# A change to a kernel

A Trainium2 kernel in Tile for eight cores. Each change is traced through the code before it is run; then its result is given, and at the end why.

## The reference

~~~python
import numpy as np
import jax
import jax.numpy as jnp
def _softmax(x, axis=-1):
    return jax.nn.softmax(x, axis=axis)
def _gelu(x):
    return jax.nn.gelu(x, approximate=True)
def _silu(x):
    return jax.nn.silu(x)
def _sigmoid(x):
    return jax.nn.sigmoid(x)
def _layernorm(x, axis=-1, eps=1e-05):
    m = jnp.mean(x, axis=axis, keepdims=True)
    v = jnp.var(x, axis=axis, keepdims=True)
    return (x - m) / jnp.sqrt(v + eps)
def _scatter_add(tgt, idx, src, axis=0):
    return tgt.at[idx].add(src)
def _segment_sum(src, seg, n):
    return jax.ops.segment_sum(src, seg, n)
kernel_name = 'mk_xattn_ffn_d1_seqx_r4_a8d2b6'
def setup_float32(seed: int=0):
    np.random.seed(seed)
    _w = jnp.asarray
    def _rec_inputs():
        import jax
        import jax.numpy as jnp
        _rk = jax.random.key(0)
        x = -0.0002928 + 1 * jax.random.normal(jax.random.fold_in(_rk, 1), (16, 256, 256), jnp.float32)
        _lenS = 256 - jax.random.randint(jax.random.fold_in(_rk, 7), (16,), 0, max(1, 256 // 4) + 1, jnp.int32)
        _lenS2 = 77 - jax.random.randint(jax.random.fold_in(_rk, 8), (16,), 0, max(1, 77 // 4) + 1, jnp.int32)
        _ctx_1024P = jax.random.normal(jax.random.fold_in(_rk, 11), (16, 16, 256), jnp.float32)
        _ctx_1024c = jax.random.dirichlet(jax.random.fold_in(_rk, 511), 0.3 * jnp.ones((16,), jnp.float32), (16, 77))
        _ctx_1024t = jnp.einsum('bsk,bkd->bsd', _ctx_1024c, _ctx_1024P)
        _ctx_1024t = _ctx_1024t * jax.lax.rsqrt(jnp.mean(jnp.square(_ctx_1024t)) + 1e-12) * 0.953939
        ctx_1024 = -1.39393e-06 + 0.999914 * (_ctx_1024t + 0.3 * jax.random.normal(jax.random.fold_in(_rk, 611), (16, 77, 256), jnp.float32))
        return (x, ctx_1024)
    x, ctx_1024 = _rec_inputs()
    def _L0_xattn_setup():
        import jax, jax.numpy as jnp
        import numpy as np
        D_MODEL = 256
        H = 16
        D_K = D_MODEL // H
        key = jax.random.key(0)
        ks = jax.random.split(key, 11)
        B, S = (2, 512)
        scale = 1.0 / np.sqrt(D_MODEL)
        inp = {'q': jax.random.normal(ks[0], (B, S, D_MODEL), jnp.float32), 'k': jax.random.normal(ks[1], (B, S, D_MODEL), jnp.float32), 'v': jax.random.normal(ks[2], (B, S, D_MODEL), jnp.float32), 'w_q': jax.random.normal(ks[3], (D_MODEL, D_MODEL), jnp.float32) * scale, 'b_q': jnp.zeros((D_MODEL,), jnp.float32), 'w_k': jax.random.normal(ks[4], (D_MODEL, D_MODEL), jnp.float32) * scale, 'b_k': jnp.zeros((D_MODEL,), jnp.float32), 'w_v': jax.random.normal(ks[5], (D_MODEL, D_MODEL), jnp.float32) * scale, 'b_v': jnp.zeros((D_MODEL,), jnp.float32), 'w_o': jax.random.normal(ks[6], (D_MODEL, D_MODEL), jnp.float32) * scale, 'b_o': jnp.zeros((D_MODEL,), jnp.float32)}
        return inp
    _L0_xattn_all = _L0_xattn_setup()
    _L0_xattn_in = {k: v for k, v in _L0_xattn_all.items() if k in ('w_q', 'b_q', 'w_k', 'b_k', 'w_v', 'b_v', 'w_o', 'b_o')}
    del _L0_xattn_all
    def _L0_ffn_setup():
        import jax, jax.numpy as jnp
        import numpy as np
        NUM_EXPERTS = 8
        TOP_K = 2
        key = jax.random.key(0)
        k1, k2, k3, k4, k5 = jax.random.split(key, 5)
        B, S, D, F = (4, 512, 256, 1024)
        return {'hidden_states': jax.random.normal(k1, (B, S, D), dtype=jnp.float32), 'router_w': jax.random.normal(k2, (D, NUM_EXPERTS), dtype=jnp.float32) * 0.02, 'gate_w': jax.random.normal(k3, (NUM_EXPERTS, D, F), dtype=jnp.float32) * 0.02, 'up_w': jax.random.normal(k4, (NUM_EXPERTS, D, F), dtype=jnp.float32) * 0.02, 'down_w': jax.random.normal(k5, (NUM_EXPERTS, F, D), dtype=jnp.float32) * 0.02}
    _L0_ffn_all = _L0_ffn_setup()
    _L0_ffn_in = {k: v for k, v in _L0_ffn_all.items() if k in ('router_w', 'gate_w', 'up_w', 'down_w')}
    del _L0_ffn_all
    return {'x': x, 'ctx_1024': ctx_1024, 'L0_xattn_w_q': _L0_xattn_in['w_q'], 'L0_xattn_b_q': _L0_xattn_in['b_q'], 'L0_xattn_w_k': _L0_xattn_in['w_k'], 'L0_xattn_b_k': _L0_xattn_in['b_k'], 'L0_xattn_w_v': _L0_xattn_in['w_v'], 'L0_xattn_b_v': _L0_xattn_in['b_v'], 'L0_xattn_w_o': _L0_xattn_in['w_o'], 'L0_xattn_b_o': _L0_xattn_in['b_o'], 'L0_ffn_router_w': _L0_ffn_in['router_w'], 'L0_ffn_gate_w': _L0_ffn_in['gate_w'], 'L0_ffn_up_w': _L0_ffn_in['up_w'], 'L0_ffn_down_w': _L0_ffn_in['down_w']}
def reference_float32(x, ctx_1024, L0_xattn_w_q, L0_xattn_b_q, L0_xattn_w_k, L0_xattn_b_k, L0_xattn_w_v, L0_xattn_b_v, L0_xattn_w_o, L0_xattn_b_o, L0_ffn_router_w, L0_ffn_gate_w, L0_ffn_up_w, L0_ffn_down_w):
    import jax
    import jax.numpy as jnp
    def _L0_xattn_ref(q, k, v, w_q, b_q, w_k, b_k, w_v, b_v, w_o, b_o):
        import jax, jax.numpy as jnp
        import numpy as np
        D_MODEL = 256
        H = 16
        D_K = D_MODEL // H
        B, S, _ = q.shape
        def proj(x, w, b):
            y = jnp.einsum('bsd,ed->bse', x, w) + b
            return y.reshape(B, -1, H, D_K).transpose(0, 2, 1, 3)
        qh = proj(q, w_q, b_q)
        kh = proj(k, w_k, b_k)
        vh = proj(v, w_v, b_v)
        scores = jnp.einsum('bhqd,bhkd->bhqk', qh, kh) / jnp.sqrt(jnp.float32(D_K))
        attn = jax.nn.softmax(scores, axis=-1)
        ctx = jnp.einsum('bhqk,bhkd->bhqd', attn, vh)
        ctx = ctx.transpose(0, 2, 1, 3).reshape(B, -1, D_MODEL)
        return jnp.einsum('bsd,ed->bse', ctx, w_o) + b_o
    def _L0_ffn_ref(hidden_states, router_w, gate_w, up_w, down_w):
        import jax, jax.numpy as jnp
        import numpy as np
        NUM_EXPERTS = 8
        TOP_K = 2
        B, S, D = hidden_states.shape
        x = hidden_states.reshape(-1, D)
        T = x.shape[0]
        logits = x @ router_w
        probs = jax.nn.softmax(logits.astype(jnp.float32), axis=-1)
        top_w, top_i = jax.lax.top_k(probs, TOP_K)
        top_w = top_w.astype(x.dtype)
        cw = jnp.zeros((T, NUM_EXPERTS), dtype=x.dtype)
        cw = cw.at[jnp.arange(T)[:, None], top_i].set(top_w)
        out = jnp.zeros_like(x)
        for e in range(NUM_EXPERTS):
            h = jax.nn.silu(x @ gate_w[e]) * (x @ up_w[e])
            out = out + cw[:, e:e + 1] * (h @ down_w[e])
        return out.reshape(B, S, D)
    x = x + _L0_xattn_ref(_layernorm(x, axis=-1), ctx_1024, ctx_1024, L0_xattn_w_q, L0_xattn_b_q, L0_xattn_w_k, L0_xattn_b_k, L0_xattn_w_v, L0_xattn_b_v, L0_xattn_w_o, L0_xattn_b_o)
    x = x + _L0_ffn_ref(_layernorm(x, axis=-1), L0_ffn_router_w, L0_ffn_gate_w, L0_ffn_up_w, L0_ffn_down_w)
    return x
_drawn_inputs = setup_float32
def setup_float32(seed=0):
    import zlib
    import numpy as np
    out = dict(_drawn_inputs(seed))
    spreads = {'L0_xattn_b_q': (0.0, 0.391),
     'L0_xattn_b_k': (0.0, 0.8),
     'L0_xattn_b_v': (0.0, 0.1),
     'L0_xattn_b_o': (0.0, 0.1)}
    factors = {'L0_ffn_router_w': 8.0,
     'L0_ffn_gate_w': 7.765,
     'L0_ffn_up_w': 7.673,
     'L0_ffn_down_w': 7.684}
    for name, (base, spread) in spreads.items():
        noise = np.random.default_rng([zlib.crc32(name.encode()), seed]).standard_normal(out[name].shape)
        drawn = base * np.exp(spread * noise) if base else spread * noise
        out[name] = jnp.asarray(drawn.astype(out[name].dtype))
    for name, factor in factors.items():
        out[name] = (out[name] * factor).astype(out[name].dtype)
    return out
def setup_inputs():
    return {k: jnp.asarray(v).astype(jnp.bfloat16) for k, v in setup_float32(0).items()}
def reference(**inputs):
    out = reference_float32(**{k: v.astype(jnp.float32) for k, v in inputs.items()})
    return jax.tree.map(lambda v: v.astype(jnp.bfloat16), out)
~~~

## The kernel

This version passes the check below. Parts that the changes do not touch are left out, as marked.

~~~python
from contextlib import ExitStack
import concourse.bass as bass
from concourse import dve_ops, mybir
from concourse.libnrt import PhysicalAddress, logical_to_physical_core_id
from concourse.replica_groups import get_dma_mask_from_physical
from concourse.masks import make_identity
F32 = mybir.dt.float32
BF = mybir.dt.bfloat16
F16 = mybir.dt.float16
I32 = mybir.dt.int32
U32 = mybir.dt.uint32
AF = mybir.ActivationFunctionType
ALU = mybir.AluOpType
AX = mybir.AxisListType
ET = mybir.EngineType
P = 128
H = 16
S = 77
E = 8
NG = 3
GH = 6
BIG = 3.3e38
def input_shard_spec():
    cores = ("core_a", "core_b", "hbm")
    return {"x": (cores, None, None), "ctx_1024": (cores, None, None)}
def core_body(tc, ins, st, out_c, open_exchange, emit_out, hooks=None):
    nc = tc.nc
    const = st.enter_context(tc.tile_pool(name="const", bufs=1))
    wts = st.enter_context(tc.tile_pool(name="wts", bufs=1))
    work = st.enter_context(tc.tile_pool(name="work", bufs=2))
# ... lines 31 to 33 left out
    att = st.enter_context(tc.tile_pool(name="att", bufs=1))
    att0 = st.enter_context(tc.tile_pool(name="att0", bufs=1))
    attw = st.enter_context(tc.tile_pool(name="attw", bufs=3))
    sched = st.enter_context(ExitStack())
    sched.enter_context(tc.manual_schedule(engines={ET.PE, ET.Activation, ET.DVE, ET.Pool}))
    w_sb = {n: att0.tile([P, 2, 256], BF, name=f"w{n}_sb") for n in "kqvo"}
    def load_w(eng, n):
        eng.dma_start(out=w_sb[n][:], in_=ins[f"L0_xattn_w_{n}"][:].rearrange("(j p) d -> p j d", p=P))
    x_sb = const.tile([P, 4, 256], BF, name="x_sb")
    c_sb = att0.tile([S, 2, 256], BF, name="c_sb")
    brow = att.tile([1, 4, 288], BF, name="brow")
    rw = att.tile([P, 2, 8], BF, name="rw")
# ... lines 46 to 55 left out
    for e in range(E):
        g = wts.tile([P, 2, 1024], BF, name=f"gate{e}")
        u = wts.tile([P, 2, 1024], BF, name=f"up{e}")
        d = wts.tile([P, 8, 256], BF, name=f"down{e}")
# ... lines 60 to 65 left out
    km_i = att.tile([P, GH], I32, name="km_i")
    nc.gpsimd.iota(km_i[:], pattern=[[-1, GH]], base=0, channel_multiplier=1)
    idb = const.tile([P, P], BF, name="idb")
    make_identity(nc, idb[:])
    mxp = [att0.tile([P, NG, 2, P], BF, name=f"mxp{b}") for b in range(2)]
    nc.gpsimd.memset(mxp[0][:].bitcast(U32), 0)
    hm_i = att.tile([P, 8], I32, name="hm_i")
    nc.gpsimd.iota(hm_i[:], pattern=[[-16, 8]], base=0, channel_multiplier=1)
    nc.gpsimd.memset(brow[:, :, 256:288], 0.0)
    for j, n in ((1, "k"), (0, "q"), (2, "v"), (3, "o")):
        nc.gpsimd.dma_start(out=brow[:, j, 0:256], in_=ins[f"L0_xattn_b_{n}"][:].unsqueeze(0))
    v_aug = att0.tile([S, 2, H, 17], F16, name="v_aug")
    nc.gpsimd.memset(v_aug[:, :, :, 16:17], 1.0)
    junk = att0.tile([P, 512], BF, name="junk")
    nc.vector.memset(junk[:], 0.0)
    kmask = att.tile([P, GH], F32, name="kmask")
    nc.vector.tensor_scalar(kmask[:], km_i[:], 96.0, -1.0, ALU.is_equal, ALU.mult)
    kbd = att0.tile([P, NG, 2, GH, S], F16, name="kbd")
    for i in range(GH):
        rows = kbd[96:128, :, :, i, :].rearrange("p g b k -> p (g b) k")
        zeros = junk[96:128, 0 : 2 * NG * S].rearrange("p (g k) -> p g k", k=S)
        if i < 4:
            nc.vector.tensor_scalar(rows, zeros, kmask[96:128, i : i + 1], None, ALU.add)
        else:
            nc.scalar.activation(rows, zeros, AF.Identity, bias=kmask[96:128, i : i + 1])
    idh = const.tile([P, P], F16, name="idh")
    nc.scalar.copy(idh[:], idb[:])
    ones_row = const.tile([1, P], BF, name="ones_row")
    nc.vector.memset(ones_row[:], 1.0)
    nhalf = const.tile([P, 4], F32, name="nhalf")
    nc.vector.memset(nhalf[:], -0.5)
    hm_a = att.tile([P, 8], F32, name="hm_a")
    nc.vector.tensor_scalar(hm_a[:], hm_i[:], 0.0, None, ALU.is_ge)
    hmask = att.tile([P, 8], F32, name="hmask")
    nc.vector.scalar_tensor_tensor(hmask[:], hm_i[:], 15.5, hm_a[:], ALU.is_lt, ALU.mult)
    ones_m = att.tile([P, P], BF, name="ones_m")
    tri = att.tile([P, P], BF, name="tri")
    iota_i = att0.tile([P, 512], I32, name="iota_i")
    iota0 = const.tile([P, 512], F16, name="iota0")
    iota1 = const.tile([P, 256], F16, name="iota1")
    iota8 = const.tile([P, 8], F32, name="iota8")
    tok_i = const.tile([P, 2], I32, name="tok_i")
    ebase = const.tile([P, 2, 8], F32, name="ebase")
    yT_e = [const.tile([P, 2, 256], BF, name=f"yT_e{j}") for j in range(3)]
    yT = [const.tile([P, 2, 768], BF, name=f"yT{b}") for b in range(2)]
    meta = [const.tile([P, 2, 2, 2], F16, name=f"meta{b}") for b in range(2)]
    meta7 = [const.tile([P, 2, 2], F16, name=f"meta7{b}") for b in range(2)]
    h = [const.tile([P, 8, 256], BF, name=f"h{j}") for j in range(2)]
    def late_constants():
        nc.gpsimd.memset(ones_m[:], 1.0)
        nc.gpsimd.affine_select(
            out=tri[:], in_=ones_m[:], pattern=[[1, P]], compare_op=ALU.is_gt, fill=0.0, base=0,
            channel_multiplier=-1,
        )
        nc.gpsimd.iota(iota_i[:], pattern=[[1, 512]], base=0, channel_multiplier=0)
        nc.gpsimd.tensor_copy(iota8[:], iota_i[:, 0:8])
        nc.gpsimd.tensor_copy(iota0[:], iota_i[:])
        nc.gpsimd.tensor_scalar(iota1[:], iota0[:, 0:256], 1.0, None, ALU.add)
        nc.gpsimd.memset(ebase[:], 2.718281828459045)
    def later_constants():
        nc.gpsimd.iota(tok_i[:], pattern=[[P, 2]], base=0, channel_multiplier=1)
        for b in range(2):
            for k in range(2):
                nc.gpsimd.tensor_copy(meta[b][:, k, :, 0], tok_i[:])
            nc.gpsimd.tensor_copy(meta7[b][:, :, 0], tok_i[:])
        nc.gpsimd.memset(h[1][:].bitcast(U32), 0)
        for t in yT_e:
            nc.gpsimd.memset(t[:].bitcast(U32), 0)
        for b in range(2):
            nc.gpsimd.memset(yT[b][:, :, 256:512].bitcast(U32), 0)
    x2h = const.tile([P, 4, 256], F16, name="x2h")
    xn2b = const.tile([P, 4, 256], BF, name="xn2b")
    top = const.tile([P, 4, 8], F32, name="top")
    tix = const.tile([P, 4, 8], U32, name="tix")
    def halves(shape, dtype, name):
        return [const.tile(shape, dtype, name=f"{name}{b}") for b in range(2)]
    pos1 = halves([P, 2, 8], F32, "pos1")
    gp = halves([P, 2, 8], F32, "gp")
    gk = halves([P, 2, 2], F32, "gk")
    cnt = halves([1, 20], I32, "cnt")
    thr = halves([1, 1], F32, "thr")
    bases = halves([1, 8], I32, "bases")
    w7 = halves([P, 2, 2], F32, "w7")
    sel = halves([P, 3, 8], BF, "sel")
    eq = halves([P, 2, 2, 8], F32, "eq")
    base = halves([P, 8], F32, "base")
    sh = halves([P, 2, 8], F32, "sh")
    ex = halves([P, 2, 8], F32, "ex")
    sm = halves([P, 2, 1], F32, "sm")
    mv1 = att.tile([P, 4, 2], F32, name="mv1")
    rstd1 = att.tile([P, 4], F32, name="rstd1")
    mv2 = const.tile([P, 4, 2], F32, name="mv2")
    rstd2 = const.tile([P, 4], F32, name="rstd2")
    def ln_sums(src, b):
        stats = work.tile([P, 2, 6], F32, name="stats")
        for j in range(2):
            nc.vector.bn_stats(stats[:, j, :], src[:, 2 * b + j, :])
        return stats
    def ln_stats(src, b, mv, rstd, stats=None):
        stats = stats or ln_sums(src, b)
        cs = slice(2 * b, 2 * b + 2)
        for j in range(2):
            nc.vector.bn_aggr(mv[:, 2 * b + j, :], stats[:, j, :])
        nc.vector.tensor_scalar(rstd[:, cs], mv[:, cs, 1], 1e-5, None, ALU.add)
        nc.gpsimd.tensor_tensor(rstd[:, cs], rstd[:, cs], nhalf[:, cs], ALU.pow)
    def ln_apply(dst, src, b, mv, rstd, cs=None):
        for c in cs or (2 * b, 2 * b + 1):
            nc.vector.tensor_scalar(
                dst[:, c, :], src[:, c, :], mv[:, c, 0:1], rstd[:, c : c + 1], ALU.subtract, ALU.mult
            )
    nmr = const.tile([P, 4], F32, name="nmr")
    def ln_bias(b):
        cs = slice(2 * b, 2 * b + 2)
        nc.vector.scalar_tensor_tensor(nmr[:, cs], mv2[:, cs, 0], -1.0, rstd2[:, cs], ALU.mult, ALU.mult)
    def ln_apply_act(b, cs=None):
        for c in cs or (2 * b, 2 * b + 1):
            nc.scalar.activation(
                xn2b[:, c, :], x2h[:, c, :], AF.Identity, scale=rstd2[:, c : c + 1], bias=nmr[:, c : c + 1]
            )
    if True:
        def ptile(shape, dtype, tag):
            return psum[tag].tile(shape, dtype, name=tag, tag=tag)
        def warm(n, tag="a", width=512):
            jp = ptile([P, 512], F32, tag)
            for i in range(n):
                nc.tensor.matmul(jp[:, 0:width], lhsT=junk[:, 0:P], rhs=junk[:, 0:width], start=True, stop=True)
        wT = {n: att.tile([P, 2, 288], BF, name=f"wT{n}") for n in "kqvo"}
        for n in "kq":
            nc.vector.memset(wT[n][:, :, 256:288], 0.0)
        def make_wT(n):
            pt = ptile([P, 2, 256], BF, "m")
            for dj in range(2):
                for ej in range(2):
                    nc.tensor.transpose(
                        pt[:, dj, ej * P : (ej + 1) * P], w_sb[n][:, ej, dj * P : (dj + 1) * P], idb[:]
                    )
            nc.scalar.copy(wT[n][:, :, 0:256], pt[:])
        xn = att0.tile([P, 4, 256], F16, name="xn")
        xnT = att0.tile([P, 2, 512], F16, name="xnT")
        cT = att0.tile([P, 2, 2, S], BF, name="cT")
        kT = att0.tile([96, NG, 2, S], F16, name="kT")
        bcol = att.tile([96, 6], F32, name="bcol")
        qT = [att0.tile([P, NG, 256], F16, name=f"qT{b}") for b in range(2)]
        rwc = att.tile([P, 2, 8], F16, name="rwc")
        ctxT = att.tile([P, 2, 512], F16, name="ctxT")
        x2hT = att.tile([P, 2, 512], F16, name="x2hT")
        zrow = att.tile([P, 8], F32, name="zrow")
        def xn_transpose(b):
            pt = ptile([P, 2, 256], F16, "m")
            for cc in range(2):
                for dj in range(2):
                    nc.tensor.transpose(
                        pt[:, dj, cc * P : (cc + 1) * P], xn[:, 2 * b + cc, dj * P : (dj + 1) * P], idh[:]
                    )
            nc.vector.tensor_copy(xnT[:, :, b * 256 : (b + 1) * 256], pt[:])
        def q_proj(b):
            qps = [ptile([96, 2, 256], F32, "a") for _ in range(2)]
            for g in range(NG):
                for dj in range(2):
                    nc.tensor.matmul(
                        qps[g // 2][:, g % 2, :], lhsT=wT["q"][:, dj, g * 96 : (g + 1) * 96],
                        rhs=xnT[:, dj, b * 256 : (b + 1) * 256], start=dj == 0, stop=dj == 1,
                    )
            for g in range(NG):
                nc.scalar.activation(
                    qT[b][0:96, g, :], qps[g // 2][:, g % 2, :], AF.Identity, bias=bcol[:, g : g + 1]
                )
        def v_proj(b):
            vp = ptile([S, 256], F32, "a")
            for dj in range(2):
                nc.tensor.matmul(vp[:], lhsT=cT[:, dj, b, :], rhs=wT["v"][:, dj, 0:256], start=dj == 0, stop=False)
            nc.tensor.matmul(vp[:], lhsT=ones_row[:, 0:S], rhs=brow[:, 2, 0:256], start=False, stop=True)
            nc.scalar.copy(v_aug[:, b, :, 0:16], vp[:].rearrange("p (h d) -> p h d", d=16))
        def make_kbd(eng, b):
            for i in range(GH):
                eng.tensor_scalar(kbd[0:96, :, b, i, :], kT[:, :, b, :], hmask[0:96, i : i + 1], None, ALU.mult)
        def row_max(dst, scores):
            with nc.allow_low_precision(reason="the row max rounded to bf16 is the softmax guard"):
                nc.vector.tensor_reduce(dst, scores, axis=AX.X, op=ALU.max)
        def score_rows(b, cc, g, dst):
            nh = 4 if g == 2 else GH
            nc.tensor.matmul(
                dst, lhsT=qT[b][0:96, g, cc * P : (cc + 1) * P],
                rhs=kbd[0:96, g, b, 0:nh, :].rearrange("p i k -> p (i k)"), start=True, stop=True,
            )
        def max_pair(b, job):
            sp = ptile([P, 2, 512], F32, "s")
            nh = 4 if job[0][1] == 2 else GH
            for j, (cc, g) in enumerate(job):
                score_rows(b, cc, g, sp[:, j, 0 : nh * S])
            cc = job[0][0]
            dst = mxp[b][:, 2, :, 96 : 96 + nh] if nh == 4 else mxp[b][:, 0:2, cc, 96 : 96 + nh]
            row_max(dst, sp[:, :, 0 : nh * S].rearrange("p f (i k) -> p f i k", k=S))
        def max_single(b, j):
            cc, g = j // NG, j % NG
            nh = 4 if g == 2 else GH
            sp = ptile([P, 512], F32, "a")
            score_rows(b, cc, g, sp[:, 0 : nh * S])
            row_max(mxp[b][:, g, cc, 96 : 96 + nh], sp[:, 0 : nh * S].rearrange("p (i k) -> p i k", k=S))
        def evac(on_act, dst, src):
            if on_act:
                nc.scalar.copy(dst, src)
            else:
                nc.vector.tensor_copy(dst, src)
        def max_rows(b, gs, on_act=False):
            mp = ptile([P, 2, 256], BF, "am"[b == 0])
            for g in gs:
                for cc in range(2):
                    nc.tensor.transpose(mp[:, g - gs[0], cc * P : (cc + 1) * P], mxp[b][:, g, cc, :], idb[:])
            n = len(gs)
            evac(on_act, qT[b][96:128, gs[0] : gs[0] + n, :], mp[96:128, 0:n, :])
        pTs, pvs, ops, lgps = {}, {}, {}, {}
        def probs(b, q, warmups=0):
# ... lines 279 to 288 left out
            pTs[b, q] = attw.tile([S, 4, 256], F16, name="pT")
            nc.scalar.activation(pTs[b, q][:], sp[0:S], AF.Exp, scale=0.25)
        def weigh(b, q):
            if q == 0:
                pvs[b] = [ptile([P, H, 17], F32, "m") for _ in range(2)]
            for k in range(4):
                h = 4 * q + k
                for cc in range(2):
                    nc.tensor.matmul(
                        pvs[b][cc][:, h, :], lhsT=pTs[b, q][:, k, cc * P : (cc + 1) * P], rhs=v_aug[:, b, h, :],
                        start=True, stop=True,
                    )
        def ctx_norm(b, cc):
            rs = att.tile([P, H, 1], F32, name=f"rs{b}{cc}")
            cn = att.tile([P, H, 16], F16, name=f"cn{b}{cc}")
            nc.vector.reciprocal(rs[:], pvs[b][cc][:, :, 16:17])
            nc.vector.tensor_tensor(cn[:], pvs[b][cc][:, :, 0:16], rs[:].to_broadcast([P, H, 16]), ALU.mult)
            return cn
        def ctx_transpose(b, cc, cn, on_act):
            c = 2 * b + cc
            pt = ptile([P, 2, P], F16, "am"[b])
            for ej in range(2):
                nc.tensor.transpose(
                    pt[:, ej, :], (cn or cns[cc])[:, ej * 8 : ej * 8 + 8, :].rearrange("p h d -> p (h d)"), idh[:]
                )
            evac(on_act, ctxT[:, :, c * P : (c + 1) * P], pt[:])
        def o_proj(b, cc):
            c = 2 * b + cc
            op = ptile([P, 256], F32, "am"[b])
            for ej in range(2):
                nc.tensor.matmul(
                    op[:], lhsT=ctxT[:, ej, c * P : (c + 1) * P], rhs=wT["o"][:, ej, 0:256], start=ej == 0, stop=False
                )
            nc.tensor.matmul(op[:], lhsT=ones_row[:], rhs=brow[:, 3, 0:256], start=False, stop=True)
            nc.vector.tensor_tensor(x2h[:, c], op[:], x_sb[:, c], ALU.add)
        def x2_transpose(b, cc, on_act, tag):
            c = 2 * b + cc
            pt = ptile([P, 2, P], F16, tag)
            for dj in range(2):
                nc.tensor.transpose(pt[:, dj, :], x2h[:, c, dj * P : (dj + 1) * P], idh[:])
            evac(on_act, x2hT[:, :, c * P : (c + 1) * P], pt[:])
        def route(b, cc):
            c = 2 * b + cc
            lgp = ptile([P, 8], F32, "am"[b])
            for dj in range(2):
                nc.tensor.matmul(
                    lgp[:], lhsT=x2hT[:, dj, c * P : (c + 1) * P], rhs=rwc[:, dj, :], start=dj == 0, stop=dj == 1
                )
            nc.vector.max(out=top[:, c, :], in_=lgp[:])
            nc.vector.max_index(out=tix[:, c, :], in_max=top[:, c, :], in_values=lgp[:])
        def select(b):
            cs = slice(2 * b, 2 * b + 2)
            for k in range(2):
                nc.vector.tensor_tensor(
                    eq[b][:, k], iota8[:].unsqueeze(1).to_broadcast([P, 2, 8]),
                    tix[:, cs, k : k + 1].to_broadcast([P, 2, 8]), ALU.is_equal,
                )
            nc.vector.tensor_tensor(sel[b][:, 0:2, :], eq[b][:, 0], eq[b][:, 1], ALU.add)
        def positions(b):
            cp = ptile([P, 3, 8], F32, "am"[b])
            nc.tensor.matmul(
                cp[:].rearrange("p c e -> p (c e)"), lhsT=tri[:], rhs=sel[b][:].rearrange("p c e -> p (c e)"),
                start=True, stop=False, skip_group_check=True,
            )
            for c in range(2):
                nc.tensor.matmul(
                    cp[:, c + 1 :, :], lhsT=ones_m[:], rhs=sel[b][:, c : c + 1, :].to_broadcast([P, 2 - c, 8]),
                    start=False, stop=c == 1, skip_group_check=True,
                )
            nc.vector.tensor_scalar(cnt[b][:, 0:8], cp[0:1, 2, :], 1.0, None, ALU.max)
            if b:
                nc.vector.tensor_scalar(thr[b][:], cp[0:1, 2, 7:8], 128.0, 256.0, ALU.subtract, ALU.mult)
                nc.vector.tensor_scalar(cnt[b][:, 8:9], thr[b][:], 256.0, 1.0, ALU.min, ALU.max)
            nc.vector.scalar_tensor_tensor(pos1[b][:], cp[:, 0:2, :], 1.0, sel[b][:, 0:2, :], ALU.add, ALU.mult)
            nc.vector.tensor_tensor_scan(base[b][:, 1:8], cp[:, 2, 0:7], zrow[:, 0:7], 0.0, ALU.add, ALU.add)
        warm(7)
        ln_stats(x_sb, 0, mv1, rstd1)
        make_wT("k")
        pt = ptile([P, 2, 2, 80], BF, "m")
        for dj in range(2):
            for b in range(2):
                nc.tensor.transpose(pt[:, dj, b, 0:S], c_sb[:, b, dj * P : (dj + 1) * P], idb[0:S, 0:S])
        nc.scalar.copy(cT[:], pt[:, :, :, 0:S])
        warm(1, "s")
        make_wT("q")
        ln_stats(x_sb, 1, mv1, rstd1)
        ln_apply(xn, x_sb, 0, mv1, rstd1)
        xn_transpose(0)
        kp = ptile([96, NG, 2 * S], F32, "a")
        for g in range(NG):
            for dj in range(2):
                nc.tensor.matmul(
                    kp[:, g, :], lhsT=wT["k"][:, dj, g * 96 : (g + 1) * 96],
# ... lines 382 to 390 left out
        nc.vector.tensor_tensor(
            kT[:].rearrange("p g b k -> p g (b k)"), kp[:], bcol[:, 3:6].unsqueeze(2).to_broadcast([96, NG, 2 * S]),
            ALU.add,
        )
        q_proj(0)
        make_kbd(nc.vector, 0)
        make_kbd(nc.gpsimd, 1)
        nc.gpsimd.memset(mxp[1][:].bitcast(U32), 0)
        ln_apply(xn, x_sb, 1, mv1, rstd1)
        warm(1, "s")
# ... lines 401 to 414 left out
        for dj in range(2):
            nc.tensor.matmul(rmean[:], lhsT=ones_m[:], rhs=rw[:, dj, :], start=dj == 0, stop=dj == 1)
        for dj in range(2):
            nc.vector.scalar_tensor_tensor(rwc[:, dj, :], rmean[:], -1.0 / 256.0, rw[:, dj, :], ALU.mult, ALU.add)
        for b in range(2):
            nc.vector.memset(sel[b][:, 2, :], 0.0)
            nc.vector.memset(base[b][:, 0:1], 0.0)
        nc.vector.memset(zrow[:], 0.0)
        probs(0, 0)
# ... lines 424 to 447 left out
        stats = work.tile([P, 2, 6], F32, name="stats")
# ... lines 449 to 452 left out
        ln_stats(x2h, 0, mv2, rstd2, stats)
        weigh(1, 0)
        probs(1, 3)
        route(0, 0)
        route(0, 1)
        select(0)
        weigh(1, 1)
        warm(3, "s")
        positions(0)
        weigh(1, 2)
        warm(4, "s")
        nc.scalar.activation(nmr[:], nhalf[:], AF.Silu)
    why = "counts of 256 tokens over 8 experts, clamped below at 1"
    engs = {ET.PE: nc.tensor, ET.Activation: nc.scalar, ET.DVE: nc.vector}
    cv, bv, wv = {}, {}, {}
    def load_counts(b):
        _, cv[b] = nc.values_load_multi_w_load_instructions(
            cnt[b][0:1, 0 : 8 + b], engines=(ET.PE, ET.Activation, ET.DVE), min_val=1, max_val=256,
            skip_runtime_bounds_check_because=why,
        )
    def load_bases(b):
        _, bv[b] = nc.values_load_multi_w_load_instructions(
            bases[b][:], engines=(ET.Pool, ET.DVE) if b else (ET.Pool,), min_val=0, max_val=512,
            skip_runtime_bounds_check_because=why,
        )
    with ExitStack() as ps:
        def at(i):
            return i // 8, i % 8
        flat = [{et: eng.shape_register(i) for et, eng in engs.items()} for i in range(16)]
        tail = {et: eng.shape_register(16) for et, eng in engs.items()}
        def set_widths(b):
            load_counts(b)
            shapes = [[(1, cv[b][e]), (1, 1), (1, 1), (1, 1)] for e in range(8)]
            for et, eng in engs.items():
                for j in (0, 4):
                    eng.move_shape([flat[8 * b + j + k][et] for k in range(4)], shapes[j : j + 4])
            if b:
                for et in (ET.PE, ET.Activation):
                    engs[et].move_shape([tail[et]], [[(1, cv[b][8]), (1, 1), (1, 1), (1, 1)]])
        def d1(ap, i, et):
            return ap.shape_from_register(flat[i][et])
        def dyn7(ap, t, et):
            return ap.shape_from_register(tail[et]) if t else ap
        oh, xg, yps = {}, {}, {}
        ew = st.enter_context(tc.tile_pool(name="ew", bufs=2))
        late = ps.enter_context(tc.tile_pool(name="late", bufs=1))
        oht = [late.tile([P, 6, 256], F16, name=f"oht{b}") for b in range(2)]
        ms = [late.tile([P, 6, 2], F32, name=f"ms{b}") for b in range(2)]
        yw = {}
        def yw_of(b):
            if b not in yw:
                yw[b] = late.tile([P, 6, 256], BF, name="yw")
            return yw[b]
        ohm, oh7 = {}, {}
        def onehot(i):
            b, e = at(i)
            oh[i] = ew.tile([P, 2, 256], BF, name="oh", bufs=3)
            for c in range(2):
                nc.vector.tensor_scalar(
                    d1(oh[i][:, c, :], i, ET.DVE) if i else oh[i][:, c, :],
                    d1(iota1[:], i, ET.DVE) if i else iota1[:], pos1[b][:, c, e : e + 1], None, ALU.is_equal,
                )
        def dispatch(i):
            b, e = at(i)
            xg[i] = ew.tile([P, 2, 256], BF, name="xg")
            xp = ptile([P, 2, 256], F32, "a")
            for dj in range(2):
                for c in range(2):
                    nc.tensor.matmul(
                        d1(xp[:, dj, :], i, ET.PE), lhsT=xn2b[:, 2 * b + c, dj * P : (dj + 1) * P],
                        rhs=d1(oh[i][:, c, :], i, ET.PE), start=c == 0, stop=c == 1,
                    )
            for dj in range(2):
                nc.scalar.activation(
                    d1(xg[i][:, dj, :], i, ET.Activation), d1(xp[:, dj, :], i, ET.Activation), AF.Copy
                )
        def gate_up(i, f):
            b, e = at(i)
            gu = ptile([P, 2, 256], F32, "f")
            for j, w in enumerate((gate[e], up[e])):
                for dj in range(2):
                    nc.tensor.matmul(
                        d1(gu[:, j, :], i, ET.PE), lhsT=w[:, dj, f * P : (f + 1) * P],
                        rhs=d1(xg[i][:, dj, :], i, ET.PE), start=dj == 0, stop=dj == 1,
                    )
            sg = ew.tile([P, 256], BF, name="sg", bufs=4)
            nc.scalar.activation(d1(sg[:], i, ET.Activation), d1(gu[:, 0, :], i, ET.Activation), AF.Silu)
            nc.vector.custom_op(
                dve_ops.TENSOR_MUL_SAT, out=d1(h[i % 2][:, f, :], i, ET.DVE), in0=d1(sg[:], i, ET.DVE),
                in1=d1(gu[:, 1, :], i, ET.DVE), s0=BIG, s1=-BIG,
            )
        def down_proj(i, q):
            b, e = at(i)
            if q == 0:
                yps[i] = ptile([P, 2, 256], F32, "a")
            dj = q // 2
            for f in range(4 * (q % 2), 4 * (q % 2) + 4):
                nc.tensor.matmul(
                    d1(yps[i][:, dj, :], i, ET.PE), lhsT=down[e][:, f, dj * P : (dj + 1) * P],
                    rhs=d1(h[i % 2][:, f, :], i, ET.PE), start=f == 0, stop=f == 7,
                )
        def down_evac(i):
            b, e = at(i)
            for dj in range(2):
                nc.scalar.activation(
                    d1(yT_e[i % 3][:, dj, :], i, ET.Activation), d1(yps[i][:, dj, :], i, ET.Activation), AF.Copy
                )
            eng = nc.gpsimd if i != 14 else nc.vector
            eng.tensor_copy(yT[b][:, :, bass.ds(bv[b][e], 256)], yT_e[i % 3][:])
        g2 = {}
        def slots_base(b):
            nc.vector.tensor_scalar(base[b][:], base[b][:], -1.0, None, ALU.add)
            if b:
                nc.vector.memset(base[b][:, 7:8], 4096.0)
        def slots_all(b):
            nc.vector.tensor_tensor(gp[b][:], pos1[b][:], base[b][:].unsqueeze(1).to_broadcast([P, 2, 8]), ALU.add)
        def slots_pick(b):
            for k in range(2):
                g2[b, k] = ew.tile([P, 2, 8], F32, name="g2", bufs=4)
                nc.vector.tensor_tensor(g2[b, k][:], gp[b][:], eq[b][:, k], ALU.mult)
        def slots_sum(b):
            for k in range(2):
                nc.vector.tensor_reduce(gk[b][:, k, :], g2[b, k][:], axis=AX.X, op=ALU.add)
        def shift_sub(b):
            cs = slice(2 * b, 2 * b + 2)
            nc.vector.tensor_tensor(sh[b][:], top[:, cs], top[:, cs, 0:1].to_broadcast([P, 2, 8]), ALU.subtract)
        def shift_scale(b):
            cs = slice(2 * b, 2 * b + 2)
            nc.vector.tensor_tensor(sh[b][:], sh[b][:], rstd2[:, cs].unsqueeze(2).to_broadcast([P, 2, 8]), ALU.mult)
        def exps(b):
            nc.gpsimd.tensor_tensor(ex[b][:], ebase[:], sh[b][:], ALU.pow)
        def weights_sum(b):
            nc.vector.tensor_reduce(sm[b][:, :, 0], ex[b][:], axis=AX.X, op=ALU.add)
        def weights_inv(b):
            nc.vector.reciprocal(sm[b][:], sm[b][:])
        def weights_mul(b):
            nc.vector.tensor_tensor(
                meta[b][:, :, :, 1].rearrange("p k c -> p c k"), ex[b][:, :, 0:2], sm[b][:].to_broadcast([P, 2, 2]),
                ALU.mult,
            )
        def weights7(b):
            for k in range(2):
                nc.vector.tensor_tensor(w7[b][:, k], meta[b][:, k, :, 1], eq[b][:, k, :, 7], ALU.mult)
        def weights7_sum(b):
            nc.vector.tensor_tensor(meta7[b][:, :, 1], w7[b][:, 0], w7[b][:, 1], ALU.add)
        def ln_apply_pool(c):
            nc.gpsimd.tensor_scalar(
                xn2b[:, c, :], x2h[:, c, :], mv2[:, c, 0:1], rstd2[:, c : c + 1], ALU.subtract, ALU.mult
            )
        def slot_onehot(b, k, c):
            if (k, c) == (0, 0):
                ohm[b] = late.tile([P, 2, 2, 512], F16, name="ohm")
            eng = nc.vector if b else nc.gpsimd
            eng.tensor_scalar(ohm[b][:, k, c, :], iota0[:], gk[b][:, k, c : c + 1], None, ALU.is_equal)
        def onehot7(b):
            oh7[b] = late.tile([P, 2, 256], F16, name="oh7")
            for c in range(2):
                nc.vector.tensor_scalar(oh7[b][:, c, :], iota1[:], pos1[b][:, c, 7:8], None, ALU.is_equal)
        def slot_meta(b):
            mp = ptile([P, 6, 2], F32, "m")
# ... lines 613 to 617 left out
                            start=(k, c) == (0, 0), stop=(k, c) == (1, 1),
                        )
            for t in range(2 * b):
                for c in range(2):
                    nc.tensor.matmul(
                        mp[:, 4 + t, :], lhsT=oh7[b][:, c, t * P : (t + 1) * P], rhs=meta7[b][:, c, :],
                        start=c == 0, stop=c == 1,
                    )
            n = 4 + 2 * b
            nc.vector.tensor_copy(ms[b][:, 0:n], mp[:, 0:n])
        def slot_targets(b, s):
            eng = nc.gpsimd if s < 4 else nc.vector
            eng.tensor_scalar(oht[b][:, s, :], iota0[:, 0:256], ms[b][:, s, 0:1], None, ALU.is_equal)
        acc, y7ps = {}, {}
        def slot_tile(b, s):
            yp = ptile([P, 2, P], BF, "f" if b and s > 1 else "a")
            for dj in range(2):
                nc.tensor.transpose(yp[:, dj, :], yT[b][:, dj, s * P : (s + 1) * P], idb[:])
            src = yp[:].rearrange("p a b -> p (a b)")
            if s % 2:
                nc.scalar.activation(yw_of(b)[:, s, :], src, AF.Copy, scale=ms[b][:, s, 1:2])
            else:
                nc.vector.tensor_scalar(yw_of(b)[:, s, :], src, ms[b][:, s, 1:2], None, ALU.mult)
        def evac_out(c):
            if c % 2:
                nc.vector.tensor_copy(out_c[c], acc[c][:])
            else:
                nc.scalar.copy(out_c[c], acc[c][:])
        def combine(c):
            b, cc = c // 2, c % 2
            acc[c] = ptile([P, 256], F32, "m")
            nc.tensor.matmul(acc[c][:], lhsT=idh[:], rhs=x2h[:, c, :], start=True, stop=False, skip_group_check=True)
            for s in range(4):
                nc.tensor.matmul(
                    acc[c][:], lhsT=oht[b][:, s, cc * P : (cc + 1) * P], rhs=yw_of(b)[:, s, :], start=False,
                    stop=(b, s) == (0, 3), skip_group_check=True,
                )
            if b == 0:
                evac_out(c)
        def down7(b, t):
            y7ps[t] = ptile([P, 256], F32, "f")
            for f in range(8):
                nc.tensor.matmul(
                    dyn7(y7ps[t][:], t, ET.PE), lhsT=h[1][:, f, t * P : (t + 1) * P],
                    rhs=dyn7(down[7][:, f, :], t, ET.PE), start=f == 0, stop=f == 7,
                )
            if t:
                nc.scalar.activation(
                    dyn7(yw_of(b)[:, 5, :], t, ET.Activation), dyn7(y7ps[t][:], t, ET.Activation), AF.Copy,
                    scale=ms[b][:, 5, 1:2],
                )
            else:
                nc.vector.tensor_scalar(yw_of(b)[:, 4, :], y7ps[0][:], ms[b][:, 4, 1:2], None, ALU.mult)
        def combine7(c):
            b, cc = c // 2, c % 2
            for t in range(2):
                nc.tensor.matmul(
                    dyn7(acc[c][:], t, ET.PE), lhsT=oht[b][:, 4 + t, cc * P : (cc + 1) * P],
                    rhs=dyn7(yw_of(b)[:, 4 + t, :], t, ET.PE), start=False, stop=t == 1, skip_group_check=True,
                )
            evac_out(c)
        ps_s.close()
        psum["f"] = ps.enter_context(tc.psum_pool(name="pf", bufs=4))
        ln_apply(xn2b, x2h, 0, mv2, rstd2)
        onehot(0)
        set_widths(0)
        warm(2)
        dispatch(0)
        weigh(1, 3)
        warm(1)
        cns = {}
        def norm(cc):
            cns[cc] = ctx_norm(1, cc)
        def later_values(b):
            nc.vector.tensor_copy(bases[b][:], base[b][0:1, :])
        later_values(0)
        load_bases(0)
        def run(f, *a):
            return lambda: f(*a)
        stats1 = work.tile([P, 2, 6], F32, name="stats")
        def sums(j):
            nc.vector.bn_stats(stats1[:, j, :], x2h[:, 2 + j, :])
        side = {
            (0, 0): [run(norm, 0)],
            (0, 1): [run(norm, 1)],
            (0, 3): [run(ctx_transpose, 1, 0, None, True)],
            (1, 0): [run(ctx_transpose, 1, 1, None, True)],
            (1, 1): [run(shift_sub, 0)],
            (1, 2): [run(o_proj, 1, 0), run(shift_scale, 0)],
            (1, 3): [run(o_proj, 1, 1), run(exps, 0)],
            (2, 0): [run(sums, 0)],
            (2, 1): [run(x2_transpose, 1, 0, True, "m"), run(sums, 1)],
            (2, 2): [run(x2_transpose, 1, 1, True, "m")],
            (2, 3): [lambda: ln_stats(x2h, 1, mv2, rstd2, stats1)],
            (3, 0): [run(route, 1, 0)],
            (3, 1): [run(route, 1, 1), run(ln_apply_pool, 2)],
            (3, 2): [run(select, 1), run(weights_sum, 0)],
            (3, 3): [run(ln_apply_pool, 3), run(weights_inv, 0)],
            (4, 0): [run(positions, 1), run(weights_mul, 0)],
            (4, 1): [run(later_values, 1), run(slots_base, 0), run(shift_sub, 1)],
            (4, 2): [run(slots_all, 0), run(shift_scale, 1)],
            (4, 3): [run(slots_pick, 0)],
            (5, 0): [run(set_widths, 1), run(slots_sum, 0), run(slots_base, 1), run(slot_onehot, 0, 0, 0)],
            (5, 1): [run(slots_all, 1), run(load_bases, 1)],
            (5, 2): [run(slots_pick, 1), run(slot_onehot, 0, 0, 1)],
            (5, 3): [run(slots_sum, 1)],
            (6, 0): [run(slot_onehot, 0, 1, 0)],
            (6, 2): [run(slot_onehot, 0, 1, 1)],
            (6, 3): [run(exps, 1)],
            (9, 0): [],
            (9, 1): [run(slot_meta, 0)],
            (9, 2): [run(slot_targets, 0, 0), run(slot_onehot, 1, 0, 0)],
            (9, 3): [run(slot_onehot, 1, 1, 0), run(slot_targets, 0, 1)],
            (10, 0): [run(weights_sum, 1), run(slot_onehot, 1, 0, 1)],
            (10, 1): [run(weights_inv, 1), run(slot_onehot, 1, 1, 1), run(slot_targets, 0, 2)],
            (10, 2): [run(weights_mul, 1), run(slot_targets, 0, 3)],
            (10, 3): [run(weights7, 1)],
            (11, 0): [run(weights7_sum, 1)],
            (11, 1): [run(onehot7, 1)],
            (11, 3): [run(slot_meta, 1)],
            (12, 0): [run(slot_targets, 1, 0), run(slot_targets, 1, 1)],
            (12, 1): [run(slot_tile, 0, 0)],
            (12, 2): [run(slot_tile, 0, 1)],
            (12, 3): [run(slot_tile, 0, 2)],
# ... lines 742 to 749 left out
        for i in range(16):
            for f in range(8):
                gate_up(i, f)
                if i == 0 and f in (3, 5, 7):
                    warm(1 + f // 5)
                if f == (4 if i else 7) and i < 14:
                    onehot(i + 2)
                if (i, f) == (0, 1):
                    onehot(1)
                turns = (0, 2, 3, 4) if i < 15 else (0, 2, 3, 3)
                if i:
                    for q in range(4):
                        if turns[q] == f:
                            down_proj(i - 1, q)
                    if f == turns[3]:
                        down_evac(i - 1)
                if i < 15 and f == (1 if i else 5):
                    dispatch(i + 1)
                if f % 2:
# ... lines 769 to 783 left out
def kernel(tc, ins, outs):
    nc = tc.nc
    pid = nc.partition_id()
    with ExitStack() as st:
        ex = st.enter_context(tc.tile_pool(name="ex", bufs=1))
        every = [ex.tile([P, 8, 256], BF, name=f"every{c}") for c in range(4)]
# ... lines 790 to 792 left out
        def open_exchange():
            opened.append(
                st_cc.enter_context(
                    tc.collective(replica_groups=[list(range(8))], shared_outs=[t[:] for t in every], sems=4)
                )
            )
        def emit():
            (cc,) = opened
            for arm in tc.SwitchCoreId([ET.Pool]):
                rank, root = arm.logical % 8, arm.logical - arm.logical % 8
                to = logical_to_physical_core_id(root, arm.node_id_4, trn_type="TRN2")
                if rank:
                    at = PhysicalAddress.from_phys(to, node_id=arm.node_id_4)
                    for c in range(4):
# ... lines 807 to 809 left out
                        )
                else:
                    cc.wait_entry_barrier(synchronizes=[])
                    for c in range(4):
# ... lines 814 to 819 left out
            with tc.If(pid == 0):
                for c in range(4):
                    eng = (nc.sync, nc.scalar)[c % 2]
                    rows = dst[c // 2, c % 2]
                    if c < 2:
                        eng.dma_start(out=rows, in_=every[c][:])
                    else:
                        eng.dma_start(out=rows[:, 0, :], in_=every[c][:, 0, :])
                        eng.dma_start(out=rows[:, 1:8, :], in_=every[c][:, 1:8, :])
        core_body(tc, ins, st, [t[:, 0, :] for t in every], open_exchange, emit)
~~~

## The check

Each version is built for the chip and then run in the instruction-level simulator with its race detector on. The run must end, and the outputs must be finite and agree with the reference within bounds. A version can fail by a data race, a semaphore race, a deadlock, NaN or inf, wrong values, a read of memory that it has not written, or a refusal by the build. The simulator fills memory that was never written with NaN and refuses most reads of bytes that still belong to an earlier tile. Tile gives a tile its slot at its first write; tiles of one tag take their slots in the order in which the code first writes them, while other ready work may be reordered; a deadlock over slots is found when the kernel is built.

## Change 1, to the kernel above

~~~diff
--- before.py
+++ after.py
@@ -107,7 +107,7 @@
     tok_i = const.tile([P, 2], I32, name="tok_i")
     ebase = const.tile([P, 2, 8], F32, name="ebase")
     yT_e = [const.tile([P, 2, 256], BF, name=f"yT_e{j}") for j in range(3)]
-    yT = [const.tile([P, 2, 768], BF, name=f"yT{b}") for b in range(2)]
+    yT = [const.tile([P, 2, 770], BF, name=f"yT{b}") for b in range(2)]
     meta = [const.tile([P, 2, 2, 2], F16, name=f"meta{b}") for b in range(2)]
     meta7 = [const.tile([P, 2, 2], F16, name=f"meta7{b}") for b in range(2)]
     h = [const.tile([P, 8, 256], BF, name=f"h{j}") for j in range(2)]
@@ -132,7 +132,7 @@
         for t in yT_e:
             nc.gpsimd.memset(t[:].bitcast(U32), 0)
         for b in range(2):
-            nc.gpsimd.memset(yT[b][:, :, 256:512].bitcast(U32), 0)
+            nc.gpsimd.memset(yT[b][:, :, 256:514].bitcast(U32), 0)
     x2h = const.tile([P, 4, 256], F16, name="x2h")
     xn2b = const.tile([P, 4, 256], BF, name="xn2b")
     top = const.tile([P, 4, 8], F32, name="top")
@@ -361,6 +361,8 @@
                 nc.vector.tensor_scalar(cnt[b][:, 8:9], thr[b][:], 256.0, 1.0, ALU.min, ALU.max)
             nc.vector.scalar_tensor_tensor(pos1[b][:], cp[:, 0:2, :], 1.0, sel[b][:, 0:2, :], ALU.add, ALU.mult)
             nc.vector.tensor_tensor_scan(base[b][:, 1:8], cp[:, 2, 0:7], zrow[:, 0:7], 0.0, ALU.add, ALU.add)
+            if b:
+                nc.vector.tensor_scalar(cnt[b][:, 9:10], base[b][0:1, 6:7], 1.0, None, ALU.add)
         warm(7)
         ln_stats(x_sb, 0, mv1, rstd1)
         make_wT("k")
@@ -467,12 +469,12 @@
     cv, bv, wv = {}, {}, {}
     def load_counts(b):
         _, cv[b] = nc.values_load_multi_w_load_instructions(
-            cnt[b][0:1, 0 : 8 + b], engines=(ET.PE, ET.Activation, ET.DVE), min_val=1, max_val=256,
+            cnt[b][0:1, 0 : 8 + 2 * b], engines=(ET.PE, ET.Activation, ET.DVE), min_val=1, max_val=256 + 257 * b,
             skip_runtime_bounds_check_because=why,
         )
     def load_bases(b):
         _, bv[b] = nc.values_load_multi_w_load_instructions(
-            bases[b][:], engines=(ET.Pool, ET.DVE) if b else (ET.Pool,), min_val=0, max_val=512,
+            bases[b][:], engines=(ET.Pool,), min_val=0, max_val=513,
             skip_runtime_bounds_check_because=why,
         )
     with ExitStack() as ps:
@@ -480,15 +482,16 @@
             return i // 8, i % 8
         flat = [{et: eng.shape_register(i) for et, eng in engs.items()} for i in range(16)]
         tail = {et: eng.shape_register(16) for et, eng in engs.items()}
-        def set_widths(b):
-            load_counts(b)
+        def set_widths(b, groups=(0, 1)):
+            if 0 in groups:
+                load_counts(b)
             shapes = [[(1, cv[b][e]), (1, 1), (1, 1), (1, 1)] for e in range(8)]
-            for et, eng in engs.items():
-                for j in (0, 4):
-                    eng.move_shape([flat[8 * b + j + k][et] for k in range(4)], shapes[j : j + 4])
-            if b:
-                for et in (ET.PE, ET.Activation):
-                    engs[et].move_shape([tail[et]], [[(1, cv[b][8]), (1, 1), (1, 1), (1, 1)]])
+            for g in groups:
+                for et, eng in engs.items():
+                    if g < 2:
+                        eng.move_shape([flat[8 * b + 4 * g + k][et] for k in range(4)], shapes[4 * g : 4 * g + 4])
+                    elif et != ET.DVE:
+                        eng.move_shape([tail[et]], [[(1, cv[b][8]), (1, 1), (1, 1), (1, 1)]])
         def d1(ap, i, et):
             return ap.shape_from_register(flat[i][et])
         def dyn7(ap, t, et):
@@ -557,12 +560,15 @@
                 nc.scalar.activation(
                     d1(yT_e[i % 3][:, dj, :], i, ET.Activation), d1(yps[i][:, dj, :], i, ET.Activation), AF.Copy
                 )
-            eng = nc.gpsimd if i != 14 else nc.vector
-            eng.tensor_copy(yT[b][:, :, bass.ds(bv[b][e], 256)], yT_e[i % 3][:])
+            if i != 14:
+                nc.gpsimd.tensor_copy(yT[b][:, :, bass.ds(bv[b][e], 256)], yT_e[i % 3][:])
+            else:
+                nc.vector.tensor_copy(yT[b][:, :, bass.ds(cv[1][9], 256)], yT_e[i % 3][:])
         g2 = {}
         def slots_base(b):
-            nc.vector.tensor_scalar(base[b][:], base[b][:], -1.0, None, ALU.add)
-            if b:
+            if b == 0:
+                nc.vector.tensor_scalar(base[b][:], base[b][:], -1.0, None, ALU.add)
+            else:
                 nc.vector.memset(base[b][:, 7:8], 4096.0)
         def slots_all(b):
             nc.vector.tensor_tensor(gp[b][:], pos1[b][:], base[b][:].unsqueeze(1).to_broadcast([P, 2, 8]), ALU.add)
@@ -632,7 +638,7 @@
         def slot_tile(b, s):
             yp = ptile([P, 2, P], BF, "f" if b and s > 1 else "a")
             for dj in range(2):
-                nc.tensor.transpose(yp[:, dj, :], yT[b][:, dj, s * P : (s + 1) * P], idb[:])
+                nc.tensor.transpose(yp[:, dj, :], yT[b][:, dj, s * P + b : (s + 1) * P + b], idb[:])
             src = yp[:].rearrange("p a b -> p (a b)")
             if s % 2:
                 nc.scalar.activation(yw_of(b)[:, s, :], src, AF.Copy, scale=ms[b][:, s, 1:2])
@@ -689,7 +695,7 @@
         def norm(cc):
             cns[cc] = ctx_norm(1, cc)
         def later_values(b):
-            nc.vector.tensor_copy(bases[b][:], base[b][0:1, :])
+            nc.vector.tensor_scalar(bases[b][:], base[b][0:1, :], float(b), None, ALU.add)
         later_values(0)
         load_bases(0)
         def run(f, *a):
@@ -717,11 +723,11 @@
             (4, 1): [run(later_values, 1), run(slots_base, 0), run(shift_sub, 1)],
             (4, 2): [run(slots_all, 0), run(shift_scale, 1)],
             (4, 3): [run(slots_pick, 0)],
-            (5, 0): [run(set_widths, 1), run(slots_sum, 0), run(slots_base, 1), run(slot_onehot, 0, 0, 0)],
+            (5, 0): [run(set_widths, 1, (0,)), run(slots_sum, 0), run(slots_base, 1), run(slot_onehot, 0, 0, 0)],
             (5, 1): [run(slots_all, 1), run(load_bases, 1)],
-            (5, 2): [run(slots_pick, 1), run(slot_onehot, 0, 0, 1)],
+            (5, 2): [run(set_widths, 1, (1,)), run(slots_pick, 1), run(slot_onehot, 0, 0, 1)],
             (5, 3): [run(slots_sum, 1)],
-            (6, 0): [run(slot_onehot, 0, 1, 0)],
+            (6, 0): [run(set_widths, 1, (2,)), run(slot_onehot, 0, 1, 0)],
             (6, 2): [run(slot_onehot, 0, 1, 1)],
             (6, 3): [run(exps, 1)],
             (9, 0): [],
~~~

### Trace

1. The hunks, in order.
   - `yT` grows from 768 to 770 columns (4 columns x 2 bytes x 2 rows spread over two tiles, 16 bytes per partition in all).
   - `later_constants` zeroes columns 256:514 instead of 256:512.
   - `positions(1)` adds a DVE write of `cnt[1][:, 9:10]` from `base[1][0:1, 6:7]`.
   - `load_counts(1)` loads ten values with bound 513; `load_bases` loads on Pool only, with bound 513.
   - `set_widths` is split into groups 0, 1 and 2.
   - `down_evac(14)` takes its offset from `cv[1][9]`.
   - `slots_base(1)` loses its `-1.0` and keeps only the memset of column 7.
   - `slot_tile` transposes `yT[b]` from column `s * P + b`.
   - `later_values` adds `float(b)`.
   - The `side` table places the three `set_widths(1, ...)` calls at (5,0), (5,2) and (6,0).

2. The width and the memset of `yT`. A row has 770 bf16, or 1540 bytes, a multiple of 4. The slice 256:514 starts at byte 512 and holds 258 bf16, which is 129 words, so the bitcast to U32 divides evenly on both `dj` rows. The largest offset is 513, and 513 + 256 = 769 fits in 770. For b = 0 nothing moves except two more zeroed columns.

3. Is every column that `slot_tile(1, s)` reads written? It reads s*128 + 1 up to s*128 + 128, so 1..128 for s = 0 and 385..512 for s = 3. Expert 0 of the second half writes at offset 0 + 1, columns 1..256, because the copy is always 256 wide. The memset covers 256..513. Column 0 of `yT[1]` is not written by any printed line, and no transpose reads it. The odd start is 2 bytes past a word; the Trainium skill's SBUF page makes the element size the alignment rule, so a bf16 operand there is legal. The unwritten-read question closes on the ranges.

4. The new count. `tensor_tensor_scan(base[b][:, 1:8], ...)` leaves `base[1][6]` as the sum of the counts of experts 0..5, which is where expert 6 begins. The line `nc.vector.tensor_scalar(cnt[b][:, 9:10], base[b][0:1, 6:7], 1.0, None, ALU.add)` follows it on DVE through tracked tiles, and Tile adds the semaphore between producer and reader. `cnt` has 20 columns. The value lies in 1..513 and matches `max_val=256 + 257 * b`. Index i = 14 is b = 1, e = 6, so `cv[1][9]` names the right expert. `load_counts(1)` at (5,0) comes after `positions(1)` at (4,0). Columns 0:8 and 8:9 are written in the same function.

5. The bound of 513 now also covers `cv[1][0..7]`, which become shape counts for 256-wide operands. The runtime values remain at most 256, since a half holds 256 tokens and each token picks an expert at most once. Whether the builder compares a shape register's bound with the operand's width is not visible in the printed lines; nothing is concluded from it.

6. The split of `set_widths`. Group 0 at (5,0) loads the counts and fills `flat[8..11]`; the first user is `onehot(8)`, called when i = 6 and f = 4. Group 1 at (5,2) fills `flat[12..15]`; its first user is `onehot(12)` at i = 10. Group 2 at (6,0) fills `tail` on PE and Activation; `dyn7` appears only in `down7` and `combine7`, which act on expert 7 of the second half. The first-half call uses the default `(0, 1)`, which gives `flat[0..7]` as before. No use precedes its fill.

7. `load_bases(1)` drops DVE. The only DVE use of `bv` was in `down_evac(14)`, now `cv[1][9]`, loaded for DVE by `load_counts`. Experts i = 8..13 use Pool and `bv[1]`, so the engines match their registers.

8. The shift on the write side. `later_values(1)` at (4,1) writes `bases[1] = base[1] + 1` before `slots_base(1)` at (5,0) puts 4096 into column 7. The ranks are 0-based in `yT_e`: `tri` keeps j - p > 0, so `cp` counts strictly earlier tokens, `pos1 = cp + 1`, and `onehot` compares `iota1` (1, 2, ...) with `pos1`, giving column `rank`. The expert's result therefore lands in `yT[1]` column base + 1 + rank. `slot_tile` reads row j from column j + 1, so row j of `yw` holds the assignment with base + rank = j. The data side is compensated exactly.

9. Does the metadata side agree? `slots_all(1)` computes `gp = pos1 + base`. Before the change base carried -1, so `gp` = base + rank. Now base[1] has no -1, since the new branch does only `nc.vector.memset(base[b][:, 7:8], 4096.0)`. So `gp` = base + rank + 1. `slots_pick` and `slots_sum` carry that into `gk[1]`. Then `slot_onehot(1, k, c)` runs `eng.tensor_scalar(ohm[b][:, k, c, :], iota0[:], gk[b][:, k, c : c + 1], None, ALU.is_equal)`. `iota0` comes from `iota_i` with base 0, so it is 0..511; the diff alters neither it nor this line. The one in `ohm[1]` stands at column base + rank + 1.

10. By hand: let expert 0 of the second half own three tokens A, B, C with ranks 0, 1, 2 and base 0. Their outputs sit in `yT[1]` columns 1, 2, 3, and `slot_tile` places them in rows 0, 1, 2. Their `gk` values are 1, 2, 3, so their token numbers and weights are at slots 1, 2, 3. Row 0 (output of A) meets an empty slot: every one-hot there is zero, weight 0. Row 1 (output of B) meets A's token and weight. Row 2 (output of C) meets B's. The next expert's first output meets C's token.

11. Could the left-out part of `slot_meta` shift the slots back? Those lines are partly left out. The diff does not edit them, and with the former `gk` of base + rank and unshifted `yT` columns they made a matching pair in the passing version. The same lines for b = 0 still see the unshifted pair, so they would have to depend on b in a way that contradicts the earlier match. `slot_targets` compares `iota0[:, 0:256]` with the token number held in `ms`, and the weight comes from `ms[b][:, s, 1:2]`; both follow the misplaced slot.

12. What remains untouched: expert 7 of the second half goes through `oh7`, whose compare uses `iota1` and `pos1[1][:, c, 7:8]` with no base, and `gk` of at least 4096 still misses every slot of `ohm`. The first half keeps `-1.0`, `float(0)` and a read offset of 0. All values on the faulty path are finite, and each slot read is written, so neither NaN nor an unwritten read arises from it.

13. Size of the error. In the second half, nearly every contribution of experts 0..6 goes to the token preceding it in slot order, scaled by that token's weight. With the FFN weights scaled by about 7.7, the products through gate, up and down are large beside the residual x, so a misassigned row exceeds any reasonable bound. Core outputs for tiles c = 2 and 3 are affected.

14. Weighing. The off-by-one between `gk[1]` and the rows of `slot_tile(1, s)` is certain on every schedule. The only competing doubt is the builder's view of the wider bound on the counts in step 5, which no printed line turns into a refusal. The forecast is a run that ends with finite but wrong values.

Verdict before the run: it gives wrong values (chance of passing: 4 in 100).

### Result

The version gave wrong values.

~~~text
AssertionError: relative error 8.614895e-01 > 2e-2
assert 0.8614895211753206 < 0.02
~~~

## Trying a fix

Steps 9 and 10 found it: the relative error 8.614895e-01 against 2e-2 fits `gk[1]` one slot above the rows of `slot_tile(1, s)`. `slots_base` dropped the subtraction. `slots_all(1)` must supply it; its one addition can absorb the constant without restoring the removed instruction.

~~~diff
--- before.py
+++ after.py
@@ -572,5 +572,7 @@
                 nc.vector.memset(base[b][:, 7:8], 4096.0)
         def slots_all(b):
-            nc.vector.tensor_tensor(gp[b][:], pos1[b][:], base[b][:].unsqueeze(1).to_broadcast([P, 2, 8]), ALU.add)
+            nc.vector.scalar_tensor_tensor(
+                gp[b][:], pos1[b][:], -float(b), base[b][:].unsqueeze(1).to_broadcast([P, 2, 8]), ALU.add, ALU.add
+            )
         def slots_pick(b):
             for k in range(2):
~~~

For b = 1, `gp` becomes `pos1 - 1 + base`, the row that `slot_tile` reads; for b = 0 it adds zero to the already lowered base. The integers are small and exact in fp32, and expert 7 stays at 4095 or more, outside `iota0`. No tile or instruction is added. The remaining risks are the broadcast operand in `scalar_tensor_tensor` and a second fault hidden behind the wrong values, such as the count in `cnt[1]` column 9; both look small. Chance of passing: 93 in 100.

The patched version passed the check.

The pass confirms the cause, though it was not run on a chip. The patch cures the fault: `slots_all(1)` takes off the one that `slots_base(1)` no longer does, so slot and row agree. It gives up nothing of the change and adds no instruction. Restoring the `-1.0` in `slots_base`, after `later_values(1)` has read `base[1]`, would be another place by the code. The pass also answers the forecast's doubt about the broadcast operand.

## Why change 1 failed

The rule comes from the code: the slot at which an assignment's token number and weight stand must be the row that its result takes in `slot_tile`. Before the change the `-1.0` in `slots_base` protected both halves: it cancelled the one in `pos1`, and `yT` was written and read without a shift.

A chip does the same arithmetic, so it would be harmed too.

The trace in hindsight. The forecast of the trace was right, by the true cause. Steps 8 to 10 decided it: data compensated, metadata not.

Step 5's doubt about the 513 bound on the counts is settled for build and simulator: the failing version ran to a comparison, and the patched version keeps the bound and passes. Step 11 rested on the left-out part of `slot_meta`; the patch leaves that part alone, and its pass bears the step out.

To carry over. When a change shifts where rows are stored and compensates at the read, check by hand with a few entries that every other index derived from the same base, here the metadata slot in `gk`, still names the same row.
